# A change to a kernel

A Trainium2 kernel in Tile. Each change is traced through the code before it is run; then its result is given, and at the end why.

## The inputs

The reference program's inputs, by name, type and shape:

~~~text
L0_attn_hidden_states: float32 [8, 256, 256]
L0_attn_Wq: float32 [2048, 256]
L0_attn_Wk: float32 [2048, 256]
L0_attn_Wv: float32 [2048, 256]
L0_attn_Wg: float32 [2048, 256]
L0_attn_Wo: float32 [256, 2048]
L0_attn_Ws1: float32 [16, 256]
L0_attn_Ws2: float32 [1024, 16]
L0_attn_bs2: float32 [1024]
L0_attn_g_norm_weight: float32 [128]
L0_ffn_gate_W_packed: int32 [2048, 128]
L0_ffn_gate_scales: float32 [2048, 8]
L0_ffn_up_W_packed: int32 [2048, 128]
L0_ffn_up_scales: float32 [2048, 8]
L0_ffn_down_W_packed: int32 [256, 1024]
L0_ffn_down_scales: float32 [256, 64]
~~~

## The kernel

This version passes the check below.

~~~python
from contextlib import ExitStack
import numpy as np
import concourse.bass as bass
import concourse.tile as tile
from concourse import mybir
from concourse._compat import with_exitstack
from concourse.masks import make_identity, make_upper_triangular
F32 = mybir.dt.float32
I32 = mybir.dt.int32
AF = mybir.ActivationFunctionType
ALU = mybir.AluOpType
AX = mybir.AxisListType
PSUM = bass.MemoryType.PSUM
P = 128
B, T, D = 8, 256, 256
H, DK, M = 16, 128, 64
MLP = 2048
NTOK = B * T
G = 512
NG = NTOK // G
TC = G // P
EPS = 1e-5
CLAMP = 32.0
SCALE = DK ** -0.5
GELU_C = 0.7978845608028654
GELU_A = 0.044715
POS = {
    "scores": (0.0, 0.04),
    "turn": 0.07,
    "logits": 0.15,
    "softmax": 0.26,
    "weights": (0.19, 0.22),
    "low": 0.2,
    "states": 0.29,
    "outputs": (0.3, 0.36),
    "back": (0.6, 0.66),
    "close": (0.1, 0.25),
    "rope": (0.36, 0.45, 0.54, 0.63),
    "vg": (0.45, 0.55, 0.75, 0.88),
}
NORMS = {1: 1, 3: 2, 5: 3}
LAST = [1.8, 2.0]
DUE = [3, 6, 6, 7, 8, 9, 10, 11, 12, 12, 13, 14, 15, 16, 17, 18, 18, 19, 20, 21, 22, 23, 24]
@with_exitstack
def layer_kernel(ctx: ExitStack, tc: tile.TileContext, a: dict, out: bass.AP):
    nc = tc.nc
    const = ctx.enter_context(tc.tile_pool(name="const", bufs=1))
    ps_p = ctx.enter_context(tc.tile_pool(name="ps", bufs=8, space=PSUM))
    ln = ctx.enter_context(tc.tile_pool(name="ln", bufs=1))
    ff = ctx.enter_context(tc.tile_pool(name="ff", bufs=2))
    de = ctx.enter_context(tc.tile_pool(name="de", bufs=1))
    aw = ctx.enter_context(tc.tile_pool(name="aw", bufs=1))
    p1 = ctx.enter_context(tc.tile_pool(name="p1", bufs=1))
    p2 = ctx.enter_context(tc.tile_pool(name="p2", bufs=2))
    chains = []
    held = {}
    def need(*gens):
        while any(c in chains for c in gens):
            tick()
    def tick():
        for c in list(chains):
            if next(c, chains) is chains:
                chains.remove(c)
    def new(pool, shape, tag, bufs=1, dtype=F32):
        users = held.setdefault(tag, [])
        if len(users) >= bufs:
            need(*users[-bufs])
        t = pool.tile(shape, dtype, tag=tag, name=tag, bufs=bufs)
        users.append([])
        at_tag[id(t)] = t, users[-1]
        return t
    at_tag = {}
    def chain(gen, *tiles):
        chains.append(gen)
        for t in tiles:
            at_tag[id(t)][1].append(gen)
        return gen
    def bank():
        return new(ps_p, [P, 512], "ps", 8)
    res = const.tile([P, NTOK // P, D], F32, tag="res", name="res")
    xT = const.tile([P, 2, NTOK], F32, tag="xT", name="xT")
    ident = const.tile([P, P], F32, tag="ident", name="ident")
    mask = const.tile([P, 3 * P], F32, tag="mask", name="mask")
    tri, ones = mask[:, 0:P], mask[:, P : 2 * P]
    nhalf = const.tile([P, TC], F32, tag="nhalf", name="nhalf")
    cos = const.tile([P, T], F32, tag="cos", name="cos")
    sin = const.tile([P, T], F32, tag="sin", name="sin")
    w_s1 = const.tile([P, 2, 64], F32, tag="w_s1", name="w_s1")
    w_s2 = const.tile([64, H * M], F32, tag="w_s2", name="w_s2")
    one_at = const.tile([64, 1], F32, tag="one_at", name="one_at")
    gw = const.tile([P, 1], F32, tag="gw", name="gw")
    w_o = const.tile([P, H, D], F32, tag="w_o", name="w_o")
    w_gate = const.tile([P, 2, MLP], F32, tag="w_gate", name="w_gate")
    w_up = const.tile([P, 2, MLP], F32, tag="w_up", name="w_up")
    w_down = const.tile([P, 2, MLP], F32, tag="w_down", name="w_down")
    w_dn = w_down.rearrange("p n (c d) -> p (n c) d", d=D)
    steps = [(g, hp) for g in range(NG) for hp in range(H // 2)]
    N = len(steps)
    wts = {}
    def load_x(g):
        nc.sync.dma_start(
            out=res[:, g * TC : (g + 1) * TC, :],
            in_=a["x"][g * G : (g + 1) * G, :].rearrange("(i p) d -> p i d", p=P),
        )
    def load_w(n, k):
        if n < N:
            w = aw.tile([P, 2, 2, 2 * DK], F32, tag=f"wts{k}", name=f"wts{k}")
            nc.sync.dma_start(out=w, in_=a["wqkvg"][steps[n][1]][:, k : k + 2])
            wts[n, k] = w
    load_x(0)
    nc.sync.dma_start(out=w_s1.rearrange("p c f -> p (c f)"), in_=a["ws1"])
    nc.sync.dma_start(out=one_at, in_=a["one_at"])
    for r in (0, 32):
        nc.sync.dma_start(out=w_s2[r : r + 16, :], in_=a["ws2"])
        nc.sync.dma_start(out=w_s2[r + 16 : r + 17, :], in_=a["bs2"])
    load_w(0, 0)
    nc.sync.dma_start(out=cos, in_=a["cos"])
    nc.sync.dma_start(out=sin, in_=a["sin"])
    load_w(0, 2)
    make_identity(nc, ident)
    nc.gpsimd.memset(ones, 1.0)
    make_upper_triangular(nc, mask[:, 0:P])
    make_upper_triangular(nc, mask[:, 2 * P : 3 * P])
    nc.gpsimd.memset(nhalf, -0.5)
    ctx.enter_context(tc.manual_schedule())
    normed = {}
    def norm(g):
        st = ln.tile([P, TC, 6], F32, tag="st", name="st")
        mv = ln.tile([P, TC, 2], F32, tag="mv", name="mv")
        rstd = ln.tile([P, TC], F32, tag="rstd", name="rstd")
        for i in range(TC):
            nc.vector.bn_stats(st[:, i, :], res[:, g * TC + i, :])
            nc.vector.bn_aggr(mv[:, i, :], st[:, i, :])
        nc.vector.tensor_scalar(rstd, mv[:, :, 1], EPS, None, ALU.add)
        nc.gpsimd.tensor_tensor(rstd, rstd, nhalf, ALU.pow)
        yield
        for h in (0, 2):
            xn = ln.tile([P, 2, D], F32, tag="xn", name="xn")
            for i in range(2):
                nc.vector.tensor_scalar(
                    xn[:, i, :], res[:, g * TC + h + i, :], mv[:, h + i, 0:1],
                    rstd[:, h + i : h + i + 1], ALU.subtract, ALU.mult,
                )
            yield
            ps = bank()
            for c in range(2):
                for i in range(2):
                    nc.tensor.transpose(
                        ps[:, (2 * c + i) * P : (2 * c + i + 1) * P], xn[:, i, c::2], ident
                    )
            t = g * G + h * P
            nc.scalar.copy(xT[:, :, t : t + 2 * P], ps.rearrange("p (c t) -> p c t", c=2))
            yield
    LD, CH = 512, 256
    packed = {}
    parts = []
    def load_packed(m):
        if m < 12:
            pk = new(de, [P, LD], "pk", 2, I32)
            sc = new(de, [P, LD], "sc", 2)
            nc.sync.dma_start(out=pk, in_=a["codes"][m])
            nc.sync.dma_start(out=sc, in_=a["scales"][m])
            packed[m] = pk, sc
    def decode_next():
        m, o = len(parts) // 2, len(parts) % 2 * CH
        if o == 0:
            load_packed(m + 1)
        q, w = m // 3, (w_gate, w_up, w_down)[m % 3]
        pks, scs = packed[m]
        pk, sc = pks[:, o : o + CH], scs[:, o : o + CH]
        f = q * LD + o if m % 3 == 2 else o // CH * (MLP // 2) + q * CH
        w = w[:, :, f : f + CH]
        u = new(de, [P, 2, CH], "u", 2, I32)
        def work():
            for k, left in enumerate((28, 24)):
                nc.vector.tensor_scalar(
                    u[:, k, :], pk, left, 6, ALU.logical_shift_left, ALU.arith_shift_right
                )
            yield
            nc.vector.tensor_scalar(u, u, 0x81C00000 - (1 << 32), None, ALU.bitwise_and)
            nc.vector.scalar_tensor_tensor(
                w, u.bitcast(F32), 2.0 ** 126, sc.unsqueeze(1).to_broadcast([P, 2, CH]),
                ALU.mult, ALU.mult,
            )
        parts.append(chain(work(), pks, scs, u))
    inter = {}
    done = {}
    left = 4 + H // 2 // 2
    def added(t):
        done[t] = done.get(t, 0) + 1
        if done[t] == left:
            nc.sync.dma_start(
                out=out[t * P : (t + 2) * P, :].rearrange("(i p) d -> p i d", p=P),
                in_=res[:, t : t + 2, :],
            )
    def add_to(t, ps):
        r = res[:, t : t + 2, :]
        nc.vector.tensor_tensor(r, ps, r, ALU.add)
        added(t)
        yield
    def blocks(q):
        return (2 * q, 2 * q + 1, 2 * q + 8, 2 * q + 9)
    def ffn_block(g, n):
        gs = slice(g * G, (g + 1) * G)
        ns = slice(n * P, (n + 1) * P)
        if g == 0 and n < 8 and n % 2 == 0:
            while len(parts) < 6 * (n // 2 + 1):
                decode_next()
                tick()
            need(*parts)
        pg = pgt = bank()
        for c in range(2):
            nc.tensor.matmul(
                pg, lhsT=w_gate[:, c, ns], rhs=xT[:, c, gs], start=c == 0, stop=c == 1
            )
        t = new(ff, [P, G], "t", 2)
        def gated():
            nc.scalar.activation(t, pg, AF.Square)
            yield
            nc.gpsimd.tensor_scalar(t, t, GELU_A, 1.0, ALU.mult, ALU.add)
            yield
            nc.vector.tensor_tensor(t, pg, t, ALU.mult)
            yield
            nc.scalar.activation(t, t, AF.Tanh, scale=GELU_C)
            yield
            nc.vector.scalar_tensor_tensor(t, t, 1.0, pg, ALU.add, ALU.mult)
        first = chain(gated(), pgt, t)
        yield
        pu = bank()
        for c in range(2):
            nc.tensor.matmul(
                pu, lhsT=w_up[:, c, ns], rhs=xT[:, c, gs], start=c == 0, stop=c == 1
            )
        it = new(ff, [P, G], "inter", 5)
        def both():
            while first in chains:
                yield
            nc.vector.scalar_tensor_tensor(it, t, 0.5, pu, ALU.mult, ALU.mult)
            yield
        inter[g, n] = it, chain(both(), t, it, pu)
    def ffn_down(g, q, i):
        need(*(inter[g, n][1] for n in blocks(q)))
        pst = bank()
        ps = pst.rearrange("p (i d) -> p i d", i=2)
        for k in range(2):
            for n in blocks(q):
                nc.tensor.matmul(
                    ps[:, k, :], lhsT=inter[g, n][0][:, (i + k) * P : (i + k + 1) * P],
                    rhs=w_dn[:, n, :], start=n == 2 * q, stop=n == 2 * q + 9,
                )
        chain(add_to(g * TC + i, ps), pst)
    def ffn():
        for q in range(4):
            for g in range(NG):
                for _ in normed.pop(g, ()):
                    pass
                for n in blocks(q):
                    yield from ffn_block(g, n)
                    yield
                for i in (0, 2):
                    ffn_down(g, q, i)
                    yield
    cos_b = cos.unsqueeze(1).to_broadcast([P, 2, T])
    sin_b = sin.unsqueeze(1).to_broadcast([P, 2, T])
    of = {n: {} for n in range(N)}
    rTs = {}
    def load_wo():
        nc.sync.dma_start(out=gw, in_=a["gw"])
        for h in range(0, H, 4):
            nc.sync.dma_start(out=w_o[:, h : h + 4, :], in_=a["wo"][:, h : h + 4, :])
    def scale_wo(h):
        nc.gpsimd.tensor_scalar(
            w_o[:, h : h + 4, :], w_o[:, h : h + 4, :], gw, 0.5, ALU.mult, ALU.mult
        )
    def low_rank(g):
        rT = p1.tile([64, G], F32, tag="rT", name="rT")
        ps = bank()
        for c in range(2):
            nc.tensor.matmul(
                ps[0:64, :], lhsT=w_s1[:, c, :], rhs=xT[:, c, g * G : (g + 1) * G],
                start=c == 0, stop=c == 1,
            )
        nc.scalar.activation(rT, ps[0:64, :], AF.Identity, bias=one_at)
        rTs[g] = rT
    def states(n):
        g, hp = steps[n]
        ms = slice(hp * P, (hp + 1) * P)
        rT, to = rTs[g], of[n]
        es = to["es"] = new(p1, [P, TC, P], "es")
        esT = to["esT"] = new(p2, [P, G], "esT", 2)
        ps, psT = bank(), bank()
        for i in range(TC):
            ts = slice(i * P, (i + 1) * P)
            nc.tensor.matmul(ps[:, ts], lhsT=rT[0:17, ts], rhs=w_s2[0:17, ms], start=True, stop=True)
            nc.tensor.matmul(
                psT[:, ts], lhsT=w_s2[32:49, ms], rhs=rT[32:49, ts], start=True, stop=True
            )
        enz = to["enz"] = new(p2, [P, G], "enz", 2)
        def work():
            both = ((esT, psT), (es.rearrange("p i m -> p (i m)"), ps))
            for t, q in both:
                nc.vector.tensor_scalar(t, q, CLAMP, -CLAMP, ALU.min, ALU.max)
            yield
            for t, q in both:
                nc.scalar.activation(t, t, AF.Exp)
            yield
            for b in range(2):
                e = esT[:, b * T : (b + 1) * T]
                nc.vector.tensor_tensor_scan(
                    enz[:, b * T : (b + 1) * T], e, e, 0.0, ALU.add, ALU.max
                )
            yield
            for i in range(TC):
                r = enz[:, i * P : (i + 1) * P]
                nc.vector.reciprocal(r, r)
                yield
        to["states"] = chain(work(), ps, psT, es, esT, enz)
    def rope(n, j, which):
        g, hp = steps[n]
        w = wts[n, 0][:, which, :, j * DK : (j + 1) * DK]
        ps = bank()
        for c in range(2):
            nc.tensor.matmul(
                ps, lhsT=w[:, c, :], rhs=xT[:, c, g * G : (g + 1) * G], start=c == 0, stop=c == 1
            )
        tag = "qk"[which]
        y = new(p2, [P, 2, T], tag, 2)
        z = new(p2, [P, 2, T], "z", 2)
        pv = ps.rearrange("p (b t) -> p b t", b=2)
        def work():
            nc.scalar.copy(z[0:64], pv[64:128])
            nc.scalar.copy(z[64:128], pv[0:64])
            nc.vector.tensor_tensor(y, pv, cos_b, ALU.mult)
            yield
            nc.gpsimd.tensor_tensor(z, z, sin_b, ALU.mult)
            nc.gpsimd.tensor_tensor(y, y, z, ALU.add)
        of[n][tag, j] = y, chain(work(), ps, y, z)
    def value(n, i):
        to = of[n]
        if i == 0:
            to["v"] = new(p2, [P, TC, 2 * DK], "v")
        v, (pst, ps) = to["v"], vg(n, 0, i)
        def work():
            nc.scalar.copy(v[:, i : i + 2, :], ps)
            yield
        to["v", i] = chain(work(), pst, v)
    def gate(n, i):
        to = of[n]
        if i == 0:
            to["sg"] = new(p2, [P, TC, 2 * DK], "sgate")
        s, (pst, ps) = to["sg"][:, i : i + 2, :], vg(n, 1, i)
        def work():
            nc.scalar.activation(s, ps, AF.Tanh, scale=0.5)
            yield
            nc.vector.scalar_tensor_tensor(s, s, 1.0, ps, ALU.add, ALU.mult)
        to["sg", i] = chain(work(), pst, to["sg"])
    def vg(n, which, i):
        g, w = steps[n][0], wts[n, 2]
        pst = bank()
        ps = pst.rearrange("p (i d) -> p i d", i=2)
        for k in range(2):
            tt = slice(g * G + (i + k) * P, g * G + (i + k + 1) * P)
            for c in range(2):
                nc.tensor.matmul(
                    ps[:, k, :], lhsT=xT[:, c, tt], rhs=w[:, which, c, :],
                    start=c == 0, stop=c == 1,
                )
        return pst, ps
    def masked(ts, pss):
        for t, ps in zip(ts, pss):
            nc.vector.tensor_tensor(t, ps[:, 0 : 3 * P], mask, ALU.mult)
        yield
    def scores(n, j):
        (q, qc), (k, kc) = of[n]["q", j], of[n]["k", j]
        need(qc, kc)
        pss, ats = [], []
        for b in range(2):
            ps = bank()
            nc.tensor.matmul(
                ps[:, 0:T], lhsT=k[:, b, 0:P], rhs=q[:, b, :], start=True, stop=True
            )
            nc.tensor.matmul(
                ps[:, T : T + P], lhsT=k[:, b, P:T], rhs=q[:, b, P:T], start=True, stop=True
            )
            pss.append(ps)
            ats.append(new(p2, [P, 3 * P], "at", 5))
        of[n]["at", j] = ats, chain(masked(ats, pss), *ats, *pss)
    def logits(n):
        to = of[n]
        need(to["at", 0][1], to["at", 1][1], to["states"])
        es, enz = to["es"], to["enz"]
        ps = bank()
        for b in range(2):
            for c, q0 in ((0, 0), (1, P)):
                for j in range(2):
                    nc.tensor.matmul(
                        ps[j * M : (j + 1) * M, b * T + q0 : (b + 1) * T],
                        lhsT=es[:, 2 * b + c, j * M : (j + 1) * M],
                        rhs=to["at", j][0][b][:, 2 * c * P : 2 * c * P + T - q0],
                        start=c == 0, stop=c == 1,
                    )
        ok = to["ok"] = new(p1, [P, G], "ok")
        def work():
            nc.vector.tensor_tensor(ok, ps, enz, ALU.mult)
            yield
        to["logits"] = chain(work(), ps, ok, enz)
    def softmax(n):
        to = of[n]
        need(to["logits"])
        ps = bank()
        for i in range(TC):
            ts = slice(i * P, (i + 1) * P)
            nc.tensor.transpose(ps[:, ts], to["ok"][:, ts], ident)
        pr = to["pr"] = new(p1, [P, TC * 2, M], "pr")
        mx = new(p2, [P, TC * 2], "mx", 2)
        sm = new(p2, [P, TC * 2], "smx", 2)
        eps = to["eps"] = new(p2, [P, TC * 2], "eps", 2)
        pv = ps.rearrange("p (k m) -> p k m", m=M)
        def work():
            nc.vector.tensor_reduce(mx, pv, AX.X, ALU.max)
            nc.vector.tensor_scalar(mx, mx, -SCALE, None, ALU.mult)
            yield
            for k in range(TC * 2):
                nc.scalar.activation(
                    pr[:, k, :], pv[:, k, :], AF.Exp, bias=mx[:, k : k + 1], scale=SCALE,
                    accum_out=sm[:, k : k + 1],
                )
            yield
            nc.vector.scalar_tensor_tensor(eps, sm, EPS, sm, ALU.mult, ALU.mult)
        to["softmax"] = chain(work(), ps, pr, mx, sm, eps)
    def turn(n):
        to = of[n]
        need(to["softmax"])
        prf, enz = to["pr"].rearrange("p k m -> p (k m)"), to["enz"]
        ps = bank()
        for i in range(TC):
            nc.tensor.transpose(ps[:, i * P : (i + 1) * P], prf[:, i * P : (i + 1) * P], ident)
        prT = to["prT"] = new(p1, [P, G], "prT")
        def work():
            nc.vector.tensor_tensor(prT, ps, enz, ALU.mult)
            yield
        to["turn"] = chain(work(), ps, prT, to["pr"], enz)
    def weights(n, b):
        to = of[n]
        need(to["turn"])
        prT, esT = to["prT"], to["esT"]
        pss, wt = [bank(), bank()], []
        t0 = b * T
        for j in range(2):
            wt.append(new(p2, [P, 3 * P], "at", 5))
        for j in range(2):
            mj = slice(j * M, (j + 1) * M)
            nc.tensor.matmul(
                pss[j][:, 0:T], lhsT=esT[mj, t0 : t0 + P], rhs=prT[mj, t0 : t0 + T],
                start=True, stop=True,
            )
            nc.tensor.matmul(
                pss[j][:, T : T + P], lhsT=esT[mj, t0 + P : t0 + T], rhs=prT[mj, t0 + P : t0 + T],
                start=True, stop=True,
            )
        to["wt", b] = wt, chain(masked(wt, pss), *wt, *pss)
    def outputs(n, j):
        to = of[n]
        need(to["wt", 0][1], to["wt", 1][1], *(to[k, i] for k in ("v", "sg") for i in (0, 2)))
        v, sg, eps = to["v"], to["sg"], to["eps"]
        pot = bank()
        po = pot.rearrange("p (i d) -> p i d", d=DK)
        for b in range(2):
            w = to["wt", b][0][j]
            v0 = v[:, 2 * b, j * DK : (j + 1) * DK]
            v1 = v[:, 2 * b + 1, j * DK : (j + 1) * DK]
            nc.tensor.matmul(po[:, 2 * b, :], lhsT=w[:, 0:P], rhs=v0, start=True, stop=True)
            nc.tensor.matmul(
                po[:, 2 * b + 1, :], lhsT=w[:, P : 2 * P], rhs=v0, start=True, stop=False
            )
            nc.tensor.matmul(
                po[:, 2 * b + 1, :], lhsT=w[:, 2 * P : 3 * P], rhs=v1, start=False, stop=True
            )
        ss = new(p2, [P, TC], "ss", 2)
        og = new(p2, [P, TC, DK], "og", 2)
        def work():
            for i in range(TC):
                nc.scalar.activation(
                    og[:, i, :], po[:, i, :], AF.Square, accum_out=ss[:, i : i + 1]
                )
            yield
            nc.vector.scalar_tensor_tensor(ss, ss, 1.0 / DK, eps[:, j::2], ALU.mult, ALU.add)
            nc.gpsimd.tensor_tensor(ss, ss, nhalf, ALU.pow)
            yield
            yield
            for i in range(TC):
                nc.vector.scalar_tensor_tensor(
                    og[:, i, :], po[:, i, :], ss[:, i : i + 1],
                    sg[:, i, j * DK : (j + 1) * DK], ALU.mult, ALU.mult,
                )
        to["og", j] = og, chain(work(), pot, ss, og, eps, sg)
    def turn_back(n, j):
        og, c = of[n]["og", j]
        need(c)
        ps = bank()
        for i in range(TC):
            nc.tensor.transpose(ps[:, i * P : (i + 1) * P], og[:, i, :], ident)
        ogT = new(p2, [P, G], "ogT", 4)
        def work():
            nc.scalar.copy(ogT, ps)
            yield
        of[n]["ogT", j] = ogT, chain(work(), ps, ogT)
    def close(n, i):
        g, hp = steps[n]
        ogT = [of[m]["ogT", j] for m in (n - 1, n) for j in range(2)]
        need(*(c for _, c in ogT))
        pst = bank()
        ps = pst.rearrange("p (i d) -> p i d", i=2)
        for k in range(2):
            for hh in range(4):
                nc.tensor.matmul(
                    ps[:, k, :], lhsT=ogT[hh][0][:, (i + k) * P : (i + k + 1) * P],
                    rhs=w_o[:, (hp // 2) * 4 + hh, :], start=hh == 0, stop=hh == 3,
                )
        chain(add_to(g * TC + i, ps), pst)
    FIRST = 2
    banks = NG * (MLP // P * 2 + 8)
    weight = [0.0] * FIRST + [1.0] * (N - 1 - FIRST) + LAST
    feeding = ffn()
    due = DUE
    def norm_part(it):
        next(it, None)
    for _ in norm(0):
        pass
    load_packed(0)
    low_rank(0)
    states(0)
    tick()
    for j in range(2):
        for which in range(2):
            rope(0, j, which)
            tick()
    load_w(1, 0)
    fed = 0
    norms = {}
    sent = 0
    for n in range(N + 1):
        at = []
        def put(place, f, *args):
            at.append((place, len(at), f, args))
        if n < N:
            g, hp = steps[n]
            if n + 1 < N:
                if hp == 7:
                    put(POS["low"], low_rank, g + 1)
                put(POS["states"], states, n + 1)
                for k, (j, which) in enumerate(((0, 0), (0, 1), (1, 0), (1, 1))):
                    put(POS["rope"][k], rope, n + 1, j, which)
                put(POS["rope"][3], load_w, n + 2, 0)
            for k, (f, i) in enumerate(((value, 0), (value, 2), (gate, 0), (gate, 2))):
                put(POS["vg"][k], f, n, i)
            put(POS["vg"][3], load_w, n + 1, 2)
            for j in range(2):
                put(POS["scores"][j], scores, n, j)
            put(POS["logits"], logits, n)
            put(POS["softmax"], softmax, n)
            if n == 1:
                put(0.5, load_wo)
            if n == 2:
                for h in range(0, H, 4):
                    put(0.3 + 0.04 * h, scale_wo, h)
            gn = NORMS.get(n)
            if gn:
                put(0.0, load_x, gn)
                it = norm(gn)
                normed[gn] = it
                for k in range(5):
                    put(0.3 + 0.12 * k, norm_part, it)
        if n:
            put(POS["turn"], turn, n - 1)
            for k in range(2):
                put(POS["weights"][k], weights, n - 1, k)
                put(POS["outputs"][k], outputs, n - 1, k)
                put(POS["back"][k], turn_back, n - 1, k)
            if n % 2 == 1 and n > 1:
                for k in range(2):
                    put(POS["close"][k], close, n - 2, 2 * k)
            if n == N:
                for k in range(2):
                    put(2.0, close, N - 1, 2 * k)
        upto = round(banks * sum(weight[: n + 1]) / sum(weight))
        for k in range(upto - fed):
            put((k + 0.5) / (upto - fed), lambda: next(feeding, None))
        fed = upto
        upto = due[n] if n < len(due) else 24
        for k in range(sent, upto):
            put((k - sent + 0.3) / (upto - sent), lambda k=k: k < len(parts) or decode_next())
        sent = max(sent, upto)
        for _, _, f, args in sorted(at, key=lambda e: e[:2]):
            f(*args)
            tick()
    while chains:
        tick()
def _tables():
    pos = np.arange(T, dtype=np.float32)
    inv = np.float32(1.0) / np.float32(10000.0) ** (
        np.arange(0, DK, 2, dtype=np.float32) / np.float32(DK)
    )
    ang = (pos[None, :] * inv[:, None].astype(np.float32)).astype(np.float32)
    c, s = np.cos(ang).astype(np.float32), np.sin(ang).astype(np.float32)
    return np.concatenate([c, c]), np.concatenate([-s, s])
def _layout(x):
    c = np.ascontiguousarray
    half = MLP // 2
    def pairs(ws):
        w = np.stack([w.T.reshape(P, 2, H // 2, 2 * DK) for w in ws])
        return c(w.transpose(3, 1, 0, 2, 4))
    def packed_in(w):
        return c(w.reshape(half, 2, -1).transpose(2, 1, 0).reshape(-1, MLP))
    def quarters(spread, of):
        ws = [packed_in(n[ff + w + of]).reshape(-1, 2, 4, 256) for w in ("gate", "up")]
        ws = [w.transpose(2, 0, 1, 3).reshape(4, -1, 512) for w in ws]
        w = n[ff + "down" + of]
        w = w.T.reshape(8, -1, D).transpose(1, 0, 2).reshape(-1, 4, 512)
        ws.append(w.transpose(1, 0, 2))
        return c(np.stack([[spread(w[q]) for w in ws] for q in range(4)]).reshape(12, P, 512))
    cos, sin = _tables()
    n = {k: np.asarray(v) for k, v in x.items()}
    at, ff = "L0_attn_", "L0_ffn_"
    return {
        "x": c(n[at + "hidden_states"].reshape(NTOK, D)),
        "wqkvg": pairs([n[at + w] for w in ("Wq", "Wk", "Wv", "Wg")]),
        "wo": c(n[at + "Wo"].T.reshape(H, DK, D).transpose(1, 0, 2)),
        "ws1": c(np.pad(n[at + "Ws1"].T.reshape(P, 2, 1, 16), [(0, 0)] * 3 + [(0, 16)]).repeat(2, 2).reshape(P, 128)),
        "one_at": (np.arange(64) % 32 == 16).astype(np.float32).reshape(64, 1),
        "ws2": c(n[at + "Ws2"].T),
        "bs2": c(n[at + "bs2"].reshape(1, H * M)),
        "gw": c(n[at + "g_norm_weight"].reshape(DK, 1)),
        "codes": quarters(lambda w: w, "_W_packed"),
        "scales": quarters(lambda w: w.repeat(16, 0), "_scales"),
        "cos": c(cos),
        "sin": c(sin),
    }
def kernel(**inputs):
    import concourse.bacc as bacc
    from concourse.bass_utils import run_bass_kernel_spmd
    nc = bacc.Bacc("TRN2", target_bir_lowering=False, num_devices=1)
    arrays, aps = {}, {}
    for name, v in _layout(inputs).items():
        key = f"in_{name}_dram"
        arrays[key] = v
        aps[name] = nc.dram_tensor(key, v.shape, mybir.dt.from_np(v.dtype), kind="ExternalInput").ap()
    out = nc.dram_tensor("out_0_dram", (NTOK, D), F32, kind="ExternalOutput").ap()
    with tile.TileContext(nc) as tc:
        layer_kernel(tc, aps, out)
    r = run_bass_kernel_spmd(nc, [arrays], core_ids=[0])
    return r.results[0]["out_0_dram"].reshape(B, T, D)
~~~

## The check

Each version is built for the chip and then run in the instruction-level simulator with its race detector on. The run must end, and the outputs must be finite and agree with the reference within bounds. A version can fail by a data race, a semaphore race, a deadlock, NaN or inf, wrong values, a read of memory that it has not written, or a refusal by the build. The simulator fills memory that was never written with NaN and refuses most reads of bytes that still belong to an earlier tile. Tile gives a tile its slot at its first write; tiles of one tag take their slots in the order in which the code first writes them, while other ready work may be reordered; a deadlock over slots is found when the kernel is built.

## Change 1, to the kernel above

~~~diff
--- before.py
+++ after.py
@@ -24,23 +24,31 @@
 SCALE = DK ** -0.5
 GELU_C = 0.7978845608028654
 GELU_A = 0.044715
-POS = {
-    "scores": (0.0, 0.04),
-    "turn": 0.07,
-    "logits": 0.15,
-    "softmax": 0.26,
-    "weights": (0.19, 0.22),
-    "low": 0.2,
-    "states": 0.29,
-    "outputs": (0.3, 0.36),
-    "back": (0.6, 0.66),
-    "close": (0.1, 0.25),
-    "rope": (0.36, 0.45, 0.54, 0.63),
-    "vg": (0.45, 0.55, 0.75, 0.88),
-}
-NORMS = {1: 1, 3: 2, 5: 3}
-LAST = [1.8, 2.0]
-DUE = [3, 6, 6, 7, 8, 9, 10, 11, 12, 12, 13, 14, 15, 16, 17, 18, 18, 19, 20, 21, 22, 23, 24]
+POS = {'scores': (0.059, 0.112),
+ 'turn': (0,),
+ 'logits': (0.144,),
+ 'softmax': (0.255,),
+ 'weights': (0.179, 0.209),
+ 'low': (0.176,),
+ 'states': (0.223,),
+ 'outputs': (0.364, 0.394),
+ 'back': (0.647, 0.702),
+ 'close': (0.136, 0.286),
+ 'rope': (0.36, 0.45, 0.54, 0.63),
+ 'vg': (0.45, 0.55, 0.75, 0.88)}
+START = {-1: {'states': (0.534,), 'rope': (0.3, 0.4, 0.5, 0.6)},
+ 0: {'vg': (0.0, 0.03, 0.06, 0.229),
+     'scores': (0.2, 0.28),
+     'states': (0.342,),
+     'logits': (0.34,),
+     'softmax': (0.5,),
+     'rope': (0.16, 0.24, 0.32, 0.45)}}
+FEED = {-1: (0.452, 1.0)}
+NORMS = {0: 1, 2: 2, 5: 3}
+NORM_AT = (0.2, 0.293, 0.427, 0.639, 0.75, 0.938)
+FIRST = [0.35, 1.41]
+LAST = [2.16, 2.05]
+DUE = [4, 6, 6, 7, 8, 8, 10, 10, 11, 12, 12, 13, 14, 15, 15, 16, 17, 18, 18, 19, 20, 22, 23, 23, 24]
 @with_exitstack
 def layer_kernel(ctx: ExitStack, tc: tile.TileContext, a: dict, out: bass.AP):
     nc = tc.nc
@@ -97,17 +105,18 @@
     steps = [(g, hp) for g in range(NG) for hp in range(H // 2)]
     N = len(steps)
     wts = {}
-    def load_x(g):
+    def load_x(t, k):
         nc.sync.dma_start(
-            out=res[:, g * TC : (g + 1) * TC, :],
-            in_=a["x"][g * G : (g + 1) * G, :].rearrange("(i p) d -> p i d", p=P),
+            out=res[:, t : t + k, :],
+            in_=a["x"][t * P : (t + k) * P, :].rearrange("(i p) d -> p i d", p=P),
         )
     def load_w(n, k):
         if n < N:
             w = aw.tile([P, 2, 2, 2 * DK], F32, tag=f"wts{k}", name=f"wts{k}")
             nc.sync.dma_start(out=w, in_=a["wqkvg"][steps[n][1]][:, k : k + 2])
             wts[n, k] = w
-    load_x(0)
+    load_x(0, 2)
+    load_x(2, 2)
     nc.sync.dma_start(out=w_s1.rearrange("p c f -> p (c f)"), in_=a["ws1"])
     nc.sync.dma_start(out=one_at, in_=a["one_at"])
     for r in (0, 32):
@@ -116,7 +125,6 @@
     load_w(0, 0)
     nc.sync.dma_start(out=cos, in_=a["cos"])
     nc.sync.dma_start(out=sin, in_=a["sin"])
-    load_w(0, 2)
     make_identity(nc, ident)
     nc.gpsimd.memset(ones, 1.0)
     make_upper_triangular(nc, mask[:, 0:P])
@@ -124,48 +132,53 @@
     nc.gpsimd.memset(nhalf, -0.5)
     ctx.enter_context(tc.manual_schedule())
     normed = {}
-    def norm(g):
-        st = ln.tile([P, TC, 6], F32, tag="st", name="st")
-        mv = ln.tile([P, TC, 2], F32, tag="mv", name="mv")
-        rstd = ln.tile([P, TC], F32, tag="rstd", name="rstd")
-        for i in range(TC):
-            nc.vector.bn_stats(st[:, i, :], res[:, g * TC + i, :])
+    def norm(g, h):
+        st = new(ln, [P, 2, 6], "st", 2)
+        mv = new(ln, [P, 2, 2], "mv", 2)
+        rstd = new(ln, [P, 2], "rstd", 2)
+        xn = new(ln, [P, 2, D], "xn", 2)
+        for i in range(2):
+            nc.vector.bn_stats(st[:, i, :], res[:, g * TC + h + i, :])
             nc.vector.bn_aggr(mv[:, i, :], st[:, i, :])
         nc.vector.tensor_scalar(rstd, mv[:, :, 1], EPS, None, ALU.add)
-        nc.gpsimd.tensor_tensor(rstd, rstd, nhalf, ALU.pow)
+        nc.gpsimd.tensor_tensor(rstd, rstd, nhalf[:, 0:2], ALU.pow)
         yield
-        for h in (0, 2):
-            xn = ln.tile([P, 2, D], F32, tag="xn", name="xn")
+        for i in range(2):
+            nc.vector.tensor_scalar(
+                xn[:, i, :], res[:, g * TC + h + i, :], mv[:, i, 0:1],
+                rstd[:, i : i + 1], ALU.subtract, ALU.mult,
+            )
+        yield
+        ps = bank()
+        for c in range(2):
             for i in range(2):
-                nc.vector.tensor_scalar(
-                    xn[:, i, :], res[:, g * TC + h + i, :], mv[:, h + i, 0:1],
-                    rstd[:, h + i : h + i + 1], ALU.subtract, ALU.mult,
-                )
-            yield
-            ps = bank()
-            for c in range(2):
-                for i in range(2):
-                    nc.tensor.transpose(
-                        ps[:, (2 * c + i) * P : (2 * c + i + 1) * P], xn[:, i, c::2], ident
-                    )
-            t = g * G + h * P
+                nc.tensor.transpose(
+                    ps[:, (2 * c + i) * P : (2 * c + i + 1) * P], xn[:, i, c::2], ident
+                )
+        t = g * G + h * P
+        def work():
             nc.scalar.copy(xT[:, :, t : t + 2 * P], ps.rearrange("p (c t) -> p c t", c=2))
             yield
+        normed.setdefault(g, []).append(chain(work(), ps, xn))
+        yield
     LD, CH = 512, 256
     packed = {}
     parts = []
     def load_packed(m):
         if m < 12:
-            pk = new(de, [P, LD], "pk", 2, I32)
-            sc = new(de, [P, LD], "sc", 2)
+            pk = new(de, [P, LD], "pk", 3, I32)
+            sc = new(de, [P, LD], "sc", 3)
             nc.sync.dma_start(out=pk, in_=a["codes"][m])
             nc.sync.dma_start(out=sc, in_=a["scales"][m])
             packed[m] = pk, sc
     def decode_next():
-        m, o = len(parts) // 2, len(parts) % 2 * CH
-        if o == 0:
+        q, k = divmod(len(parts), 6)
+        m, o = 3 * q + (0, 1, 0, 1, 2, 2)[k], (0, 0, CH, CH, 0, CH)[k]
+        if k == 1 and q:
             load_packed(m + 1)
-        q, w = m // 3, (w_gate, w_up, w_down)[m % 3]
+        if k >= 4:
+            load_packed(3 * q + k - 1)
+        w = (w_gate, w_up, w_down)[m % 3]
         pks, scs = packed[m]
         pk, sc = pks[:, o : o + CH], scs[:, o : o + CH]
         f = q * LD + o if m % 3 == 2 else o // CH * (MLP // 2) + q * CH
@@ -198,16 +211,17 @@
         nc.vector.tensor_tensor(r, ps, r, ALU.add)
         added(t)
         yield
+    def decoded(k):
+        while len(parts) < k:
+            decode_next()
+            tick()
+        need(*parts[:k])
     def blocks(q):
         return (2 * q, 2 * q + 1, 2 * q + 8, 2 * q + 9)
     def ffn_block(g, n):
         gs = slice(g * G, (g + 1) * G)
         ns = slice(n * P, (n + 1) * P)
-        if g == 0 and n < 8 and n % 2 == 0:
-            while len(parts) < 6 * (n // 2 + 1):
-                decode_next()
-                tick()
-            need(*parts)
+        decoded(6 * (n % 8 // 2) + 2 * (n // 8) + 2)
         pg = pgt = bank()
         for c in range(2):
             nc.tensor.matmul(
@@ -239,6 +253,7 @@
             yield
         inter[g, n] = it, chain(both(), t, it, pu)
     def ffn_down(g, q, i):
+        decoded(6 * q + 6)
         need(*(inter[g, n][1] for n in blocks(q)))
         pst = bank()
         ps = pst.rearrange("p (i d) -> p i d", i=2)
@@ -252,8 +267,7 @@
     def ffn():
         for q in range(4):
             for g in range(NG):
-                for _ in normed.pop(g, ()):
-                    pass
+                need(*normed[g])
                 for n in blocks(q):
                     yield from ffn_block(g, n)
                     yield
@@ -273,6 +287,7 @@
             w_o[:, h : h + 4, :], w_o[:, h : h + 4, :], gw, 0.5, ALU.mult, ALU.mult
         )
     def low_rank(g):
+        need(*normed[g])
         rT = p1.tile([64, G], F32, tag="rT", name="rT")
         ps = bank()
         for c in range(2):
@@ -280,12 +295,15 @@
                 ps[0:64, :], lhsT=w_s1[:, c, :], rhs=xT[:, c, g * G : (g + 1) * G],
                 start=c == 0, stop=c == 1,
             )
-        nc.scalar.activation(rT, ps[0:64, :], AF.Identity, bias=one_at)
-        rTs[g] = rT
+        def work():
+            nc.scalar.activation(rT, ps[0:64, :], AF.Identity, bias=one_at)
+            yield
+        rTs[g] = rT, chain(work(), ps)
     def states(n):
         g, hp = steps[n]
         ms = slice(hp * P, (hp + 1) * P)
-        rT, to = rTs[g], of[n]
+        (rT, c), to = rTs[g], of[n]
+        need(c)
         es = to["es"] = new(p1, [P, TC, P], "es")
         esT = to["esT"] = new(p2, [P, G], "esT", 2)
         ps, psT = bank(), bank()
@@ -518,78 +536,73 @@
                     rhs=w_o[:, (hp // 2) * 4 + hh, :], start=hh == 0, stop=hh == 3,
                 )
         chain(add_to(g * TC + i, ps), pst)
-    FIRST = 2
     banks = NG * (MLP // P * 2 + 8)
-    weight = [0.0] * FIRST + [1.0] * (N - 1 - FIRST) + LAST
+    weight = FIRST + [1.0] * (N + 2 - len(FIRST) - len(LAST)) + LAST
     feeding = ffn()
-    due = DUE
-    def norm_part(it):
-        next(it, None)
-    for _ in norm(0):
-        pass
-    load_packed(0)
-    low_rank(0)
-    states(0)
-    tick()
-    for j in range(2):
-        for which in range(2):
-            rope(0, j, which)
-            tick()
-    load_w(1, 0)
-    fed = 0
-    norms = {}
-    sent = 0
-    for n in range(N + 1):
+    for m in range(2):
+        load_packed(m)
+    load_w(0, 2)
+    load_packed(2)
+    fed = sent = 0
+    for n in range(-1, N + 1):
         at = []
-        def put(place, f, *args):
+        pos = START.get(n, {})
+        def put(name, k, f, *args):
+            place = pos.get(name, POS[name])
+            at.append((place[k], len(at), f, args))
+        def put_at(place, f, *args):
             at.append((place, len(at), f, args))
-        if n < N:
-            g, hp = steps[n]
-            if n + 1 < N:
-                if hp == 7:
-                    put(POS["low"], low_rank, g + 1)
-                put(POS["states"], states, n + 1)
-                for k, (j, which) in enumerate(((0, 0), (0, 1), (1, 0), (1, 1))):
-                    put(POS["rope"][k], rope, n + 1, j, which)
-                put(POS["rope"][3], load_w, n + 2, 0)
+        def put_norm(g, places):
+            halves = [norm(g, h) for h in (0, 2)]
+            for k, place in enumerate(places):
+                put_at(place, next, halves[k % 2])
+        if n == -1:
+            put_norm(0, [0.0] * 4 + [0.1] * 2)
+            put_at(0.2, low_rank, 0)
+        if n + 1 < N:
+            if n >= 0 and steps[n][1] == 7:
+                put("low", 0, low_rank, steps[n][0] + 1)
+            put("states", 0, states, n + 1)
+            for k, (j, which) in enumerate(((0, 0), (0, 1), (1, 0), (1, 1))):
+                put("rope", k, rope, n + 1, j, which)
+            put("rope", 3, load_w, n + 2, 0)
+        if 0 <= n < N:
             for k, (f, i) in enumerate(((value, 0), (value, 2), (gate, 0), (gate, 2))):
-                put(POS["vg"][k], f, n, i)
-            put(POS["vg"][3], load_w, n + 1, 2)
+                put("vg", k, f, n, i)
+            put("vg", 3, load_w, n + 1, 2)
             for j in range(2):
-                put(POS["scores"][j], scores, n, j)
-            put(POS["logits"], logits, n)
-            put(POS["softmax"], softmax, n)
-            if n == 1:
-                put(0.5, load_wo)
-            if n == 2:
-                for h in range(0, H, 4):
-                    put(0.3 + 0.04 * h, scale_wo, h)
-            gn = NORMS.get(n)
-            if gn:
-                put(0.0, load_x, gn)
-                it = norm(gn)
-                normed[gn] = it
-                for k in range(5):
-                    put(0.3 + 0.12 * k, norm_part, it)
-        if n:
-            put(POS["turn"], turn, n - 1)
+                put("scores", j, scores, n, j)
+            put("logits", 0, logits, n)
+            put("softmax", 0, softmax, n)
+        if n == 1:
+            put_at(0.5, load_wo)
+        if n == 2:
+            for h in range(0, H, 4):
+                put_at(0.3 + 0.04 * h, scale_wo, h)
+        gn = NORMS.get(n)
+        if gn:
+            put_at(0.0, load_x, gn * TC, TC)
+            put_norm(gn, NORM_AT)
+        if n > 0:
+            put("turn", 0, turn, n - 1)
             for k in range(2):
-                put(POS["weights"][k], weights, n - 1, k)
-                put(POS["outputs"][k], outputs, n - 1, k)
-                put(POS["back"][k], turn_back, n - 1, k)
+                put("weights", k, weights, n - 1, k)
+                put("outputs", k, outputs, n - 1, k)
+                put("back", k, turn_back, n - 1, k)
             if n % 2 == 1 and n > 1:
                 for k in range(2):
-                    put(POS["close"][k], close, n - 2, 2 * k)
+                    put("close", k, close, n - 2, 2 * k)
             if n == N:
                 for k in range(2):
-                    put(2.0, close, N - 1, 2 * k)
-        upto = round(banks * sum(weight[: n + 1]) / sum(weight))
+                    put_at(2.0, close, N - 1, 2 * k)
+        upto = round(banks * sum(weight[: n + 2]) / sum(weight))
+        lo, hi = FEED.get(n, (0.0, 1.0))
         for k in range(upto - fed):
-            put((k + 0.5) / (upto - fed), lambda: next(feeding, None))
+            put_at(lo + (hi - lo) * (k + 0.5) / (upto - fed), next, feeding, None)
         fed = upto
-        upto = due[n] if n < len(due) else 24
+        upto = DUE[n + 1] if n + 1 < len(DUE) else 24
         for k in range(sent, upto):
-            put((k - sent + 0.3) / (upto - sent), lambda k=k: k < len(parts) or decode_next())
+            put_at((k - sent + 0.3) / (upto - sent), lambda k=k: k < len(parts) or decode_next())
         sent = max(sent, upto)
         for _, _, f, args in sorted(at, key=lambda e: e[:2]):
             f(*args)
~~~

### Trace

1. The hunks, in the diff's order.
 - `POS` becomes tuples. `START`, `FEED`, `NORM_AT`, `FIRST`, `LAST` and `DUE` are new or retuned, so emission order moves.
 - `load_x(t, k)` loads pieces of `res`. `load_w(0, 2)` moves to just before the loop.
 - `norm(g, h)` works per half: `st`, `mv`, `rstd` and `xn` get two slots each, and the copy to `xT` becomes a chain kept in `normed[g]`.
 - `pk` and `sc` get three slots; the decode order and its loads change.
 - `decoded(k)` gates `ffn_block` and `ffn_down`; `ffn` calls `need(*normed[g])`.
 - `low_rank` defers its activation to a chain, and `states` waits on it.
 - The prologue becomes trip n = -1 of the loop, with `put` and `put_at`.

2. Norm halves. `put_norm` calls `next` on `halves[k % 2]` six times, three per half, and `norm` has three `yield`s, so no StopIteration arises. Both `xn` tiles are live together and the tag has two slots. The next group's `xn` waits on `users[-2]`, the earlier copy chain, and the transposes reading that tile were emitted before that chain. `nhalf[:, 0:2]` matches `rstd` [P, 2], and both are in SBUF for GpSimd.

3. Does `normed[g]` exist when `ffn` asks? Each (q, g) takes 8 + 2 = 10 calls, and 160 calls exist. `sum(weight)` = 1.76 + 30 + 4.21 = 35.97, about 4.448 calls per unit.
 - Cumulative calls: n=-1: 2; n=0: 8; n=1: 12; n=2: 17; n=3: 21; n=4: 26; n=5: 30; n=6: 35.
 - Group 1 starts at call 11 (n=1), its norm being in n=0. Group 2 starts at call 21 (n=3), norm in n=2. Group 3 starts at call 31 (n=6), norm in n=5.
 - Group 0 is fed first at 0.452 + 0.548/4 = 0.589 of n=-1, after the norm at 0.1.
 No KeyError follows, and `need(*normed[g])` emits the copies before the matmuls read `xT`. The weight list has 2 + 30 + 2 = 34 entries for 34 trips.

4. Decode. For q=0 the order of m is 0, 1, 0, 1, 2, 2; m = 0, 1, 2 are loaded up front. At k=4 `load_packed(3q+3)` reuses the slot of m=3q, whose parts k=0 and k=2 are registered on that tile. At k=5, 3q+4 reuses 3q+1 (parts 1 and 3). At k=1 of the next q, m+1 reuses the previous down tile (parts 4 and 5). `need(*users[-bufs])` emits those reads first, and `packed` is filled before each use. The last load asks for m=12 and `if m < 12` skips it.

5. Does the gate cover every weight read? A part with o=0 writes columns from 256q, blocks 2q and 2q+1; o=256 writes 1024 + 256q, blocks 2q+8 and 2q+9. For n=0 the gate is `decoded(2)`: gate and up, low half. For n=8 it is 4; for n=15 it is 18 + 2 + 2 = 22. Down waits for 6q+6. All reads are covered.

6. SBUF bytes per partition.
 - const: res and xT 32768; ident, mask, cos, sin, w_s1, w_s2 8704; w_o 16384; three FFN weights 49152; small tiles about 96. Sum 107104.
 - ln: 4096 + 256 = 4352. ff: 4096 + 10240 = 14336. de: 6144 + 6144 + 4096 = 16384. aw: 8192. p1: 10240.
 - p2: esT, enz, q, k, z, v, sgate 28672; at 7680; small 256; og 4096; ogT 8192. Sum 48896.
 Total 209504. The Trainium skill's SBUF page leaves about 208 KiB usable; about 3,300 remain. Padding each small slot to 128 bytes adds 1568 and still fits.

7. Slot order in a middle trip (n ≥ 1). Order: turn(n-1) 0, scores 0.059 and 0.112, logits 0.144, weights(n-1) 0.179 and 0.209, states(n+1) 0.223, softmax 0.255, outputs(n-1) 0.364 and 0.394, value 0.45.
 - `es` has one slot: logits reads at 0.144, before states at 0.223.
 - `esT` has two: weights(n-1) reads until 0.209, before 0.223.
 - `at` has five, eight uses a trip: the second wt tile reuses the first score tile (read at 0.144); the next trip's second score tile reuses the first wt tile (read by 0.394).
 - `v` has one: outputs at 0.394, before 0.45. `pr`: turn at 0, before softmax at 0.255. `prT`: weights of the earlier trip precede turn.
 - `rT`: states(7) reads in n=6; low_rank(1) comes at 0.176 of n=7, then states(8) at 0.223, with `need(c)`.

8. Trip 0 has its own order: value 0.0 and 0.03, gate 0.06 and 0.229, rope(1) 0.16, 0.24, 0.32, 0.45, scores(0) 0.2 and 0.28, logits 0.34, states 0.342. `wts[0, 2]` was loaded before the loop, and `load_w(1, 2)` sorts after the second gate by index. `es` is read at 0.34, before 0.342.

9. Is `q` safe there? `q` has two slots, held by q(0,0) and q(0,1). rope(1,0,0) at 0.16 makes a third, and the tick after it emits `nc.vector.tensor_tensor(y, pv, cos_b, ALU.mult)`. The reader of q(0,0) is scores(0,0) at 0.2, emitted later. `new` waits only for the writer chain, so the first write must wait on a later-emitted PE read. k(1,0) at 0.24, q(1,1) at 0.32 and k(1,1) at 0.45 all follow their readers; this is the single inversion.

10. Does that wait close a cycle? The VectorE write waits for the PE scores matmuls. They need q(0,0) and k(0,0), written in trip -1, and two banks. Counting back eight banks from scores: rope(1), pg of block 1, gate, value, value, pu of block 0, rope(0,1,1), pg of block 0. The first scores bank reuses pg of block 0, whose five-step gated chain began at 0.589 of n=-1 and ended many ticks before 0.16. The second reuses rope(0,1,1), also finished. PE has only the rope(1,0,0) matmuls in between, which do not need `y`. So PE can reach scores while VectorE waits; the slot frees and VectorE goes on. No cycle between engines exists. Only a builder forcing one order across all engines under `manual_schedule` would stop here, and the printed lines do not show that.

11. PSUM and the tail. The low-rank and norm banks are now registered with their chains, so `bank()` emits evacuation before reuse. At n=32 only turn, weights, outputs, turn_back, close and the last feeds run; `close(31)` at 2.0 follows both turn_backs. Each `res` pair still collects 4 + 4 adds before the store.

12. Weighing: indices, weights, space and single-slot tags close. The riskiest access is the `y` write of rope(1,0,0), closed by the PE stream, where scores(0,0) depends on nothing after that write. A build deadlock on that slot is the remaining risk; a pass is forecast.

Verdict before the run: it passes the check (chance of passing: 66 in 100).

### Result

The version passed the check. It also gave the right result on a Trainium2 chip.

## Why change 1 passed

A near version deadlocked:

~~~text
DeadlockException: Deadlock detected!
Tile wts0_495 (needed by I-496, InstDMACopy from kernel.py::116) is waiting for a slot of tag 'wts0' (without tag= or offset=, a tile's tag is its name) of pool 'aw' (bufs=1); all of that tag's slots are held by wts0_250.
Tile es_331 (needed by I-348, InstTensorScalarPtr from kernel.py::320) is waiting for a slot of tag 'es' (without tag= or offset=, a tile's tag is its name) of pool 'p1' (bufs=1); all of that tag's slots are held by es_205.
If the tiles on a line above must be live at the same time, raise bufs= for their tag or give some of them another tag.
  line 662, in kernel: with tile.TileContext(nc) as tc:
~~~

From that version to this one:

~~~diff
--- before.py
+++ after.py
@@ -25,29 +25,29 @@
 GELU_C = 0.7978845608028654
 GELU_A = 0.044715
-POS = {
-    "scores": (0.0, 0.04),
-    "turn": (0.07,),
-    "logits": (0.15,),
-    "softmax": (0.26,),
-    "weights": (0.19, 0.22),
-    "low": (0.2,),
-    "states": (0.29,),
-    "outputs": (0.3, 0.36),
-    "back": (0.6, 0.66),
-    "close": (0.1, 0.25),
-    "rope": (0.36, 0.45, 0.54, 0.63),
-    "vg": (0.45, 0.55, 0.75, 0.88),
-}
-START = {
-    -1: {"states": (0.45,), "rope": (0.3, 0.4, 0.5, 0.6)},
-    0: {"vg": (0.0, 0.03, 0.06, 0.1), "scores": (0.13, 0.2), "states": (0.16,), "logits": (0.35,),
-        "softmax": (0.5,), "rope": (0.25, 0.4, 0.55, 0.7)},
-}
-FEED = {-1: (0.6, 1.0)}
+POS = {'scores': (0.059, 0.112),
+ 'turn': (0,),
+ 'logits': (0.144,),
+ 'softmax': (0.255,),
+ 'weights': (0.179, 0.209),
+ 'low': (0.176,),
+ 'states': (0.223,),
+ 'outputs': (0.364, 0.394),
+ 'back': (0.647, 0.702),
+ 'close': (0.136, 0.286),
+ 'rope': (0.36, 0.45, 0.54, 0.63),
+ 'vg': (0.45, 0.55, 0.75, 0.88)}
+START = {-1: {'states': (0.534,), 'rope': (0.3, 0.4, 0.5, 0.6)},
+ 0: {'vg': (0.0, 0.03, 0.06, 0.229),
+     'scores': (0.2, 0.28),
+     'states': (0.342,),
+     'logits': (0.34,),
+     'softmax': (0.5,),
+     'rope': (0.16, 0.24, 0.32, 0.45)}}
+FEED = {-1: (0.452, 1.0)}
 NORMS = {0: 1, 2: 2, 5: 3}
-NORM_AT = (0.3, 0.32, 0.45, 0.5, 0.6, 0.65)
-FIRST = [0.4, 1.0]
-LAST = [1.8, 2.0]
-DUE = [4, 6, 6, 7, 8, 9, 10, 10, 11, 12, 12, 13, 14, 15, 16, 16, 17, 18, 18, 19, 20, 21, 22, 23, 24]
+NORM_AT = (0.2, 0.293, 0.427, 0.639, 0.75, 0.938)
+FIRST = [0.35, 1.41]
+LAST = [2.16, 2.05]
+DUE = [4, 6, 6, 7, 8, 8, 10, 10, 11, 12, 12, 13, 14, 15, 15, 16, 17, 18, 18, 19, 20, 22, 23, 23, 24]
 @with_exitstack
 def layer_kernel(ctx: ExitStack, tc: tile.TileContext, a: dict, out: bass.AP):
~~~

Trip 0 was the fragile place. `es` has one slot; `logits(0)` reads it on the PE, while `states(1)` writes its successor on VectorE by `nc.vector.tensor_scalar(t, q, CLAMP, -CLAMP, ALU.min, ALU.max)`. The override `'states': (0.342,)` with `'logits': (0.34,)` emits the reads first, and `need(to["at", 0][1], to["at", 1][1], to["states"])` puts both masked products ahead of them.

The near version had `"scores": (0.13, 0.2), "states": (0.16,), "logits": (0.35,)`. The new `es` write then stood on VectorE before the masking of `scores(0, 1)`. It waited for `logits(0)`, which waited for that masking: a cycle. The message names this side: `es_331`, needed by I-348, waits while `es_205` holds the slot. The `wts0_495` line is likely a consequence: `load_w(2, 0)` needs the slot whose remaining rope readers stand behind the stalled work.

The passing order has its own inversion: `rope(1, 0, 0)` at 0.16 takes a third `q` before `scores(0, 0)` at 0.2. It is harmless because that PE read needs nothing that VectorE issues after the blocked `y` write. The rule, from the code and message: a write waiting for a slot must not precede, on its engine, work the slot's last reader needs.

The trace in hindsight. Step 8 closed the place where the near version broke: `es` is "read at 0.34, before 0.342". Steps 9 and 10 decided the remaining inversion on `q`. The recount agrees: the eight banks before `scores(0, 0)` run back to pg of block 0, no feed call falls between 0.16 and 0.2, and the slot totals sum to 209504 bytes. Two details of the trace are false, and neither changes its outcome. Step 4 says that the last load asks for m=12: for q=3, `load_packed(3 * q + k - 1)` asks for 12 at k=4 and for 13 at k=5, and `if m < 12` skips both. Step 5's column ranges hold only for gate and up parts: a down part starts at `q * LD + o`, and `decoded(6 * q + 6)` covers it.

The result settles step 10's doubt about a builder "forcing one order across all engines": the `q` wait was accepted and ran. Step 10 left that builder question to unseen behaviour. Step 12 named `y` as the riskiest write; the near version failed on `es` instead, a place that step 8 had already closed.

To carry over. When emission positions are retuned under a fixed schedule, check each tag's next first write against the last read of the tile it replaces, trip by trip with the special first trips included. If the write comes first, follow whether that reader needs later work from the writing engine.
